# Hand-over from the in-edge pass to the out-edge pass: the first two out groups' loads, one-hot matrices and carried columns prepared earlier, with scratch areas rearranged

A Trainium2 kernel in raw Bass, reviewed for correctness before it was run.

## The reference

~~~python
import numpy as np
import jax
import jax.numpy as jnp
def _softmax(x, axis=-1):
    return jax.nn.softmax(x, axis=axis)
def _gelu(x):
    return jax.nn.gelu(x, approximate=True)
def _silu(x):
    return jax.nn.silu(x)
def _sigmoid(x):
    return jax.nn.sigmoid(x)
def _layernorm(x, axis=-1, eps=1e-05):
    m = jnp.mean(x, axis=axis, keepdims=True)
    v = jnp.var(x, axis=axis, keepdims=True)
    return (x - m) / jnp.sqrt(v + eps)
def _scatter_add(tgt, idx, src, axis=0):
    return tgt.at[idx].add(src)
def _segment_sum(src, seg, n):
    return jax.ops.segment_sum(src, seg, n)
kernel_name = 'mk_gnn_resnorm_d2_gnn_r8_118ed0'
def setup_inputs(seed: int=0):
    np.random.seed(seed)
    _w = jnp.asarray
    def _rec_inputs():
        import jax
        import jax.numpy as jnp
        _gk = jax.random.key(seed)
        x = -0.0002117 + 1 * jax.random.normal(jax.random.fold_in(_gk, 1), (6250, 256), jnp.float32)
        _s = jax.random.randint(jax.random.fold_in(_gk, 2), (50000,), 0, 6250, jnp.int32)
        _d = jax.random.randint(jax.random.fold_in(_gk, 3), (50000,), 0, 6250, jnp.int32)
        _loop = jnp.arange(6250, dtype=jnp.int32)
        src = jnp.concatenate([_s, _d, _loop])
        dst = jnp.concatenate([_d, _s, _loop])
        _o = jnp.argsort(dst, stable=True)
        src = src[_o]
        dst = dst[_o]
        edge_weight = jax.random.uniform(jax.random.fold_in(_gk, 13), (106250,), jnp.float32, 0.0, 0.999998)
        edge_weight_n2 = jax.random.uniform(jax.random.fold_in(_gk, 14), (106250,), jnp.float32, 0.0, 0.999998)
        return (x, src, dst, edge_weight, edge_weight_n2)
    x, src, dst, edge_weight, edge_weight_n2 = _rec_inputs()
    def _L0_gnn_setup():
        import jax, jax.numpy as jnp
        import numpy as np
        N_NODES = 12500
        N_EDGES = 100000
        DIM = 256
        EPS = 1e-05
        key = jax.random.key(seed)
        ks = jax.random.split(key, 12)
        H = DIM
        s = 1.0 / np.sqrt(H)
        s2 = 1.0 / np.sqrt(2 * H)
        return {'feat': jax.random.normal(ks[0], (N_NODES, DIM), dtype=jnp.float32), 'src': jax.random.randint(ks[1], (N_EDGES,), 0, N_NODES, dtype=jnp.int32), 'dst': jax.random.randint(ks[2], (N_EDGES,), 0, N_NODES, dtype=jnp.int32), 'iw': jax.random.uniform(ks[3], (N_EDGES,), dtype=jnp.float32), 'ow': jax.random.uniform(ks[4], (N_EDGES,), dtype=jnp.float32), 'gamma': jnp.ones((DIM,), jnp.float32), 'beta': jnp.zeros((DIM,), jnp.float32), 'W_in': jax.random.uniform(ks[5], (H, H), jnp.float32, -s, s), 'b_in': jax.random.uniform(ks[6], (H,), jnp.float32, -s, s), 'W_out': jax.random.uniform(ks[7], (H, H), jnp.float32, -s, s), 'b_out': jax.random.uniform(ks[8], (H,), jnp.float32, -s, s), 'W_x2i': jax.random.uniform(ks[9], (2 * H, 2 * H), jnp.float32, -s2, s2), 'b_x2i': jax.random.uniform(ks[10], (2 * H,), jnp.float32, -s2, s2), 'W_h2h': jax.random.uniform(ks[11], (H, 2 * H), jnp.float32, -s, s)}
    _L0_gnn_all = _L0_gnn_setup()
    _L0_gnn_in = {k: v for k, v in _L0_gnn_all.items() if k in ('gamma', 'beta', 'W_in', 'b_in', 'W_out', 'b_out', 'W_x2i', 'b_x2i', 'W_h2h')}
    del _L0_gnn_all
    def _L1_gnn_setup():
        import jax, jax.numpy as jnp
        import numpy as np
        N = 12500
        E = 400000
        F_IN = 256
        F_OUT = 256
        def _spmm(edge_index, edge_weight, x, n):
            dst, src = (edge_index[0], edge_index[1])
            msg = edge_weight[:, None] * x[src]
            return jax.ops.segment_sum(msg, dst, num_segments=n)
        key = jax.random.key(seed)
        k1, k2, k3, k4, k5 = jax.random.split(key, 5)
        feature = jax.random.normal(k1, (N, F_IN), dtype=jnp.float32)
        edge_index = jax.random.randint(k2, (2, E), 0, N)
        edge_weight = jax.random.uniform(k3, (E,), dtype=jnp.float32)
        stdv = 1.0 / np.sqrt(F_OUT)
        weight = jax.random.uniform(k4, (F_IN, F_OUT), dtype=jnp.float32, minval=-stdv, maxval=stdv)
        bias = jax.random.uniform(k5, (F_OUT,), dtype=jnp.float32, minval=-stdv, maxval=stdv)
        return {'feature': feature, 'edge_weight': edge_weight, 'weight': weight, 'bias': bias, 'edge_index': edge_index, 'mode': 2}
    _L1_gnn_all = _L1_gnn_setup()
    _L1_gnn_in = {k: v for k, v in _L1_gnn_all.items() if k in ('weight', 'bias')}
    del _L1_gnn_all
    return {'x': x, 'src': src, 'dst': dst, 'edge_weight': edge_weight, 'edge_weight_n2': edge_weight_n2, 'L0_gnn_gamma': _L0_gnn_in['gamma'], 'L0_gnn_beta': _L0_gnn_in['beta'], 'L0_gnn_W_in': _L0_gnn_in['W_in'], 'L0_gnn_b_in': _L0_gnn_in['b_in'], 'L0_gnn_W_out': _L0_gnn_in['W_out'], 'L0_gnn_b_out': _L0_gnn_in['b_out'], 'L0_gnn_W_x2i': _L0_gnn_in['W_x2i'], 'L0_gnn_b_x2i': _L0_gnn_in['b_x2i'], 'L0_gnn_W_h2h': _L0_gnn_in['W_h2h'], 'L1_gnn_weight': _L1_gnn_in['weight'], 'L1_gnn_bias': _L1_gnn_in['bias']}
def reference(x, src, dst, edge_weight, edge_weight_n2, L0_gnn_gamma, L0_gnn_beta, L0_gnn_W_in, L0_gnn_b_in, L0_gnn_W_out, L0_gnn_b_out, L0_gnn_W_x2i, L0_gnn_b_x2i, L0_gnn_W_h2h, L1_gnn_weight, L1_gnn_bias):
    import jax
    import jax.numpy as jnp
    def _L0_gnn_ref(feat, src, dst, iw, ow, gamma, beta, W_in, b_in, W_out, b_out, W_x2i, b_x2i, W_h2h):
        import jax, jax.numpy as jnp
        import numpy as np
        N_NODES = 12500
        N_EDGES = 100000
        DIM = 256
        EPS = 1e-05
        N = feat.shape[0]
        num_steps = 1
        mean = jnp.mean(feat, axis=0)
        var = jnp.var(feat, axis=0)
        h = (feat - mean) * jax.lax.rsqrt(var + EPS) * gamma + beta
        for _ in range(num_steps):
            feat_in = h @ W_in + b_in
            feat_out = h @ W_out + b_out
            a_in = jax.ops.segment_sum(feat_in[src] * iw[:, None], dst, num_segments=N)
            a_out = jax.ops.segment_sum(feat_out[dst] * ow[:, None], src, num_segments=N)
            a = jnp.concatenate((a_in, a_out), axis=1)
            xi = a @ W_x2i + b_x2i
            hh = h @ W_h2h
            i_i, i_n = jnp.split(xi, 2, axis=1)
            h_i, h_n = jnp.split(hh, 2, axis=1)
            input_gate = jax.nn.sigmoid(i_i + h_i)
            new_gate = jnp.tanh(i_n + h_n)
            h = new_gate + input_gate * (h - new_gate)
        return h
    def _L1_gnn_ref(feature, edge_weight, weight, bias, edge_index, mode):
        import jax, jax.numpy as jnp
        import numpy as np
        N = 12500
        E = 400000
        F_IN = 256
        F_OUT = 256
        def _spmm(edge_index, edge_weight, x, n):
            dst, src = (edge_index[0], edge_index[1])
            msg = edge_weight[:, None] * x[src]
            return jax.ops.segment_sum(msg, dst, num_segments=n)
        if mode in (1, 2):
            feature = feature - jnp.mean(feature, axis=0, keepdims=True)
        if mode == 2:
            std = jnp.std(feature, axis=0, ddof=1) + 0.0001
            feature = feature / std
        support = _spmm(edge_index, edge_weight, feature, feature.shape[0])
        output = support @ weight
        return output + bias
    edge_index = jnp.stack([src, dst])
    x = _layernorm(x + _L0_gnn_ref(x, src, dst, edge_weight, edge_weight_n2, L0_gnn_gamma, L0_gnn_beta, L0_gnn_W_in, L0_gnn_b_in, L0_gnn_W_out, L0_gnn_b_out, L0_gnn_W_x2i, L0_gnn_b_x2i, L0_gnn_W_h2h), axis=-1)
    x = _layernorm(x + _L1_gnn_ref(x, edge_weight, L1_gnn_weight, L1_gnn_bias, edge_index, 2), axis=-1)
    return x
_drawn_inputs = setup_inputs
def setup_inputs(seed=0):
    import zlib
    import numpy as np
    out = dict(_drawn_inputs(seed))
    spreads = {'L0_gnn_gamma': (1.0, 0.2), 'L0_gnn_beta': (0.0, 0.1)}
    factors = {'L0_gnn_b_x2i': 8.0}
    for name, (base, spread) in spreads.items():
        noise = np.random.default_rng([zlib.crc32(name.encode()), seed]).standard_normal(out[name].shape)
        drawn = base * np.exp(spread * noise) if base else spread * noise
        out[name] = jnp.asarray(drawn.astype(out[name].dtype))
    for name, factor in factors.items():
        out[name] = (out[name] * factor).astype(out[name].dtype)
    return out
~~~

## The kernel before

This version passed the check below.

Parts that the change does not touch are left out, as marked.

~~~python
import concourse.bass as bass
import concourse.mybir as mybir
from contextlib import ExitStack
P = 128
N, D, E = 6250, 256, 106250
NT = -(-N // P)
NTP = NT + 1
FULL = N // P
TAIL = N - FULL * P
CPG = 4
GE = CPG * P
NG = -(-(E // GE + NT) // 8) * 8
NG_PLAIN = -(-(-(-E // GE)) // 8) * 8
NC = NG * CPG
NM = NG_PLAIN * CPG
NX = NC - NM
UR = 256
NU = E // UR + NT
RW = 4
SUMS = 258
MW = 260
MROWS = NU * UR + NG * GE - E
SPAN = 6
SPANS = FULL // SPAN
FIRST = 20
GATES = 3
RING = 4
LAST_ROWS = 11
LAST_HOTS = 6
LAST_SUMS = 3
NCH = -(-(E // P + NT) // (4 * CPG)) * 4 * CPG
DEST_BITS = 10
EPS = 1e-5
F32 = mybir.dt.float32
I32 = mybir.dt.int32
ALU = mybir.AluOpType
ACT = mybir.ActivationFunctionType
AX = mybir.AxisListType
# ... lines 39 to 59 left out
def gnn_program(nc, x, src, dst, edge_weight, edge_weight_n2, gamma, beta, w_in, b_in, w_out, b_out,
                w_x2i, b_x2i, w_h2h, w_l1, b_l1, out):
    ctx = ExitStack()
    with ctx:
        def sb(name, shape, dt=F32):
            return ctx.enter_context(nc.sbuf_tensor(name, shape, dt))
        def dram(name, shape, dt=F32):
            return nc.dram_tensor(name, shape, dt, kind="Internal").ap()
        class Semaphores(dict):
            def __missing__(self, name):
                self[name] = ctx.enter_context(nc.semaphore(name))
                return self[name]
        S = Semaphores()
# ... lines 73 to 82 left out
        X_AT = RING * CPG * MW + 2 * NC
        work = sb("work", [P, X_AT + 4160])
        def area(at, shape, dt=F32):
            n = 1
            for d in shape:
# ... lines 88 to 94 left out
        flat_c = node_c[:, :, :].rearrange("p t d -> p (t d)")
        def part_c(k, n=1):
            return flat_c[:, k * NC:(k + n) * NC]
        win, mask, scan, rank, half_win, half_unit, upper_half, win_b = (part_c(k) for k in range(8))
# ... lines 99 to 125 left out
        ident, ones, upper = sb("ident", [P, P]), sb("ones", [P, P]), sb("upper", [P, P])
        iota = sb("iota", [P, P])
        iota_w = sb("iota_w", [P, NTP])
        iota_u = flat_c[:, 12 * NC:12 * NC + NU]
        iota_c = part_c(8)[:, 0:2 * NU]
        row_f = part_c(9)[0:1, 0:NU]
        pcol = sb("pcol", [P, 1])
        cnt, ends, starts = sb("cnt", [P, NTP]), sb("ends", [P, NTP]), sb("starts", [P, NTP])
        alig, aligi = sb("alig", [P, NTP]), sb("aligi", [P, NTP], I32)
        basew, diag = sb("basew", [P, NTP]), sb("diag", [P, NTP])
        endcol = sb("endcol", [P, 1])
        aligc, endsc = part_c(10)[:, 0:NTP], part_c(10)[:, NTP:2 * NTP]
        aligci = part_c(11)[:, 0:NTP].bitcast(I32)
        endcol_c, spare_col = sb("endcol_c", [P, 1]), sb("spare_col", [P, 1])
        chunk_wins = sb("chunk_wins", [1, NCH // 4], I32)
        two_dests = sb("two_dests", [1, NU // 2], I32)
        dlow, dhigh = sb("dlow", [P, 2]), sb("dhigh", [P, 2])
        dlowi, dwini = sb("dlowi", [P, 2], I32), sb("dwini", [P, 2], I32)
        wide, widest = sb("wide", [P, 2]), sb("widest", [P, 1])
        flag = sb("flag", [1, 1], I32)
        low_tab = sb("low_tab", [1, NG], I32)
        low_two = sb("low_two", [1, NG // 2], I32)
        four_wins = sb("four_wins", [1, NU // 4], I32)
        wins_f = part_c(11)[0:1, P:P + NU // 4]
        pair_row = sb("pair_row", [1, NU // 2], I32)
        fill_row, flat_row = sb("fill_row", [1, NTP], I32), sb("flat_row", [1, 1], I32)
        zeros = sb("zeros", [P, 1, MW])
        stage = sb("stage", [P, RING, CPG], I32)
        bn6, mv, rstd = sb("bn6", [P, 2, 6]), sb("mv", [P, 4, 2]), sb("rstd", [P, 4, 1])
        mv_all, rstd_all = kept[:, 0:2 * NT].rearrange("p (t k) -> p t k", k=2), kept[:, 2 * NT:3 * NT]
        big = area(0, [RING, CPG, MW])
        hot_at = RING * CPG * MW
        hot = area(hot_at, [2, CPG, P])
        hot_b = [area(hot_at + 1024 + k * GE, [CPG, P]) for k in range(2)] + [v.rearrange("p (a b) -> p a b", b=P) for v in (bio_b, bx_b)]
        hot_w = area(hot_at + 1024, [2, CPG, P])
        hot_ahead = area(hot_at + 4928, [GE])
        tab = area(hot_at + 2048, [2, D])
        place_b = area(hot_at + 2560, [2, GE])
        extra = hot_at + 3584
        cx, cg, ct = (area(extra + a, [n]) for a, n in ((0, D), (D, 3 * D), (4 * D, D)))
        pair = area(hot_at + 2048, [RING, 4, MW])
        gates_in = columns[:, 8 * D:8 * D + GATES * 4 * D].rearrange("p (k n) -> p k n", k=GATES)
        ub, gb = area(2048, [2, 2 * D]), area(3072, [2, 2 * D])
        st = area(hot_at, [2, 4, P])
        node_rows = area(hot_at + 2048, [2, D])
        result = area(0, [2 * RING, D])
        xn, hn = area(hot_at + 1024, [2, D]), area(hot_at + 1536, [2, D])
        shifted = area(hot_at + 1024, [2, 2 * D])
        mean_t = area(hot_at + 2048, [2, P])
        last_hot = [hot[:, k, :, :] for k in range(2)] + [area(hot_at + 2304 + k * GE, [CPG, P]) for k in range(LAST_HOTS - 2)]
        last_rows = [big[:, k, :, 0:D] for k in range(RING)] + [area(hot_at + 2304 + (LAST_HOTS - 2) * GE, [CPG, D])] + [
            columns[:, 4 * NU + k * CPG * D:4 * NU + (k + 1) * CPG * D].rearrange("p (j d) -> p j d", d=D)
            for k in range(LAST_ROWS - RING - 1)]
        xs, xt = area(X_AT, [RING, 2 * D]), area(X_AT + 3904, [D])
        shift_t, bio_t, w_t = area(X_AT + 2048, [2, P]), area(X_AT + 2304, [4, P]), area(X_AT + 2880, [8, P])
        const_row = xs[0:1, 2:4, :]
        in_sums = node_a[:, :, :].rearrange("p t d -> p (t d)").rearrange("p (k n) -> p k n", k=2)
        low_tiles = NTP // 2
        in_w_row = flat_c[0:1, low_tiles * MW:low_tiles * MW + NTP * P]
        in_w = sb("in_w", [P, NT])
        neg_mean = in_w
        const_b = area(0, [2, 2 * D])
        def hot_flat(h):
            return hot[:, h, :, :].rearrange("p a b -> p (a b)")
        def halves(v):
            return v.rearrange("p (k n) -> p k n", k=2)
        def bank(name, n=1):
            return ctx.enter_context(nc.psum_tensor(name, [P, n * 2 * D], F32))
        banks23, banks67 = bank("ps23", 2), bank("ps67", 2)
        ps = [bank("ps0"), bank("ps1")] + [banks23[:, k * 2 * D:(k + 1) * 2 * D] for k in range(2)] + [bank("ps4"), bank("ps5")]
        ps += [banks67[:, k * 2 * D:(k + 1) * 2 * D] for k in range(2)]
        unit, picked = banks23[:, 0:NM], banks67[:, 0:NM]
        numbers_in, numbers_out, rows_out = banks67[:, NM:NM + P], ps[5][:, 0:P], ps[5][:, P:P + 1]
        def tile_of(table, t, d=D):
            return table[:, bass.ds(t, 1), 0:d].rearrange("p o d -> p (o d)")
        def row_view(v):
            return v.rearrange("(o n) -> o n", o=1)
        edges = ((src, raw_si, "ends_loaded"), (dst, raw_di, "ends_loaded"),
                 (edge_weight, raw[2], "weight_loaded"), (edge_weight_n2, raw[3], "weight_loaded"))
        PLAIN, ALL = NG_PLAIN // RING, NG // RING
        PAIRS = NU // 2
        def pairs_of(g):
            done = [(n * PAIRS + RING * (PLAIN - FIRST) - 1) // (RING * (PLAIN - FIRST)) for n in (g - RING * FIRST, g + 1 - RING * FIRST)]
            return list(range(max(done[0], 0), min(done[1], PAIRS)))
        PACKED = NTP // 2
        LOW_BITS, WIN_BITS = 13, 6
        RANKED = 14
        CLEARED = 2 * NTP // 5
        LAST = NCH // CPG
        LAST_TURNS = LAST // RING
        LOADS_W = 11 * 16
        STATS = FULL // 2 + 1
        SUMMED = FULL // (2 * RING)
        SQUARED = SUMMED + 1 + FULL // 4
        SHIFTS = SQUARED + 5
        XPAIRS = FULL // 2
        X_SHIFT = 1 + XPAIRS // RING
        PREP = RANKED
        BATCHES = -(-NT // RING)
# ... lines 225 to 228 left out
        def _(sp):
# ... lines 230 to 249 left out
            sp.dma_start(group_row.rearrange("(h g) -> g h", h=2), dlowi[:, :],
                         allow_slow_non_contiguous=True).then_inc(S["low_tabs"], 16)
            sp.dma_start(place_row.rearrange("(h g q) -> g h q", h=2, q=GE),
                         raw_place.rearrange("p (h q) -> p h q", h=2)).then_inc(S["places_stored"], 16)
            sp.wait_ge(S["low_tabs"], 16)
            sp.dma_start(low_tab[:, :], row_view(group_row)).then_inc(S["low_tabs"], 16)
            sp.wait_ge(S["places_stored"], 16)
            sp.wait_ge(S["low_tabs"], 32)
            def x_load(q, s):
                sp.dma_start(xs[:, s, :].rearrange("p (t d) -> p t d", t=2),
                             x[2 * q * P:(2 * q + 2) * P, :].rearrange("(t p) d -> p t d", p=P)).then_inc(S[f"xs_loaded{s}"], 16)
            sp.dma_start(xt[0:TAIL, :], x[FULL * P:N, :]).then_inc(S["xt_loaded"], 16)
            for q in range(XPAIRS):
                need(sp, S["x_used"], q - RING + 1)
                x_load(q, q % RING)
            for q in range(XPAIRS):
                need(sp, S["x_used"], XPAIRS - RING + q + 1 if q < RING else 0)
                need(sp, S["x_sq_used"], q - RING + 1)
                x_load(q, q % RING)
            sp.wait_ge(S["rows_ready"], 1)
            for w in range(NTP):
                r = nc.sync.value_load(fill_row[0:1, w:w + 1], min_val=0, max_val=NU * UR)
                sp.dma_start(messages[bass.ds(r, UR), :].rearrange("(p j) c -> p j c", p=P),
                             zeros[:, :, :].broadcast_to([P, UR // P, MW])).then_inc(S["zero_rows"], 16)
            sp.wait_ge(S["const_made"], 1)
            sp.dma_start(const_rows.rearrange("(o k) n -> o (k n)", o=1), const_row.rearrange("p k n -> p (k n)")).then_inc(S["const_moved"], 16)
            sp.wait_ge(S["const_moved"], 16)
            sp.wait_ge(S["prep_mm"], 4)
            sp.dma_start(cx, x[0:P, :]).then_inc(S["cx_loaded"], 16)
            def out_loads(g, s):
                need(sp, S["out_mm"], g - 1)
                r = nc.sync.value_load(low_tab[0:1, bass.ds(g, 1)], min_val=0, max_val=N - P)
                sp.dma_start(tab[:, s % 2, :], x[bass.ds(r, P), :]).then_inc(S[f"out_load{s % 2}"], 16)
                sp.dma_start(place_b[:, s % 2, :],
                             row_view(place_row[bass.ds(g * GE, GE)]).broadcast_to([P, GE])).then_inc(S[f"out_load{s % 2}"], 16)
            def out_turn(i, first=False):
                for s in range(RING):
                    out_loads(RING * i + s, s)
                    if first and s == 1:
                        sp.wait_ge(S["slots_ready"], 1)
                        sp.dma_start(in_w_row.rearrange("p (k d) -> p k d", d=D),
                                     zeros[0:1, :, 0:D].broadcast_to([1, NTP * P // D, D])).then_inc(S["row_cleared"], 16)
                    if s == 2 and is_tile(i):
                        sp.wait_ge(S["c_h"], i + 1)
                        sp.wait_ge(S["c_turned"], i + 1)
                        if isinstance(i, int) and i + 1 == FULL:
                            sp.dma_start(cx[0:TAIL, :], x[FULL * P:N, :]).then_inc(S["cx_loaded"], 16)
                        elif is_tile(i + 1):
                            sp.dma_start(cx, x[bass.ds((i + 1) * P, P), :]).then_inc(S["cx_loaded"], 16)
                    if s == 3 and is_tile(i):
                        sp.wait_ge(S["c_sum"], i + 1)
                        sp.dma_start(gate_rows[bass.ds(i * P, P), :], cg).then_inc(S["c_stored"], 16)
            out_turn(0, first=True)
            with sp.Fori(1, FULL - 1) as i:
                out_turn(i)
            for i in range(FULL - 1, PLAIN):
                out_turn(i)
            with sp.If(general):
                with sp.Fori(PLAIN, ALL) as i:
                    for s in range(RING):
                        out_loads(RING * i + s, s)
            sp.wait_ge(S["w_summed"], 1)
            sp.dma_start(weight_rows.rearrange("(o t) p -> o (t p)", o=1), in_w_row[:, 0:NT * P]).then_inc(S["row_moved"], 16)
# ... lines 313 to 340 left out
            sp.dma_start(const_b.rearrange("p k n -> p (k n)"),
                         const_rows.rearrange("(o k) n -> o (k n)", o=1).broadcast_to([P, 4 * D])).then_inc(S["const_moved"], 16)
            def x1_store(k, n=SPAN):
                sp.wait_ge(S["x1_made"], k * SPAN + n)
# ... lines 345 to 372 left out
        def _(pool):
# ... lines 374 to 385 left out
            nc.gpsimd.iota(iota_w[:, :], [[1, NTP]], base=0, channel_multiplier=0,
                           allow_small_or_imprecise_dtypes=True).then_inc(S["constants"], 2)
            pool.wait_ge(S["flagged"], 1)
            general = nc.gpsimd.value_load(flag[0:1, 0:1], min_val=0, max_val=1)
# ... lines 390 to 458 left out
        def _(act):
# ... lines 460 to 487 left out
            def x_square(q, s, p=P, n=2):
                act.wait_ge(S["x_shifted"], q + 1)
                act.sem_inc(S["may"], 1)
                nc.scalar.activation(xs[0:p, s, 0:n * D], xs[0:p, s, 0:n * D], ACT.Square).then_inc(S["x_sq"], 1)
            def in_scale(i, s):
                act.wait_ge(S[f"in_rows{s}"], (i + 1) * 16 * CPG)
# ... lines 494 to 520 left out
            def weights_turned():
                act.wait_ge(S["prep_mm"], 1)
                nc.scalar.activation(w_t[:, 0:4, :], ps[3][:, :].rearrange("p (k n) -> p k n", k=4), ACT.Copy)
                nc.scalar.activation(w_t[:, 4:8, :], ps[0][:, :].rearrange("p (k n) -> p k n", k=4), ACT.Copy).then_inc(S["prep_out"], 1)
            def biases_turned():
                act.wait_ge(S["prep_mm"], 2)
                nc.scalar.activation(bio_t, ps[1][:, :].rearrange("p (k n) -> p k n", k=4), ACT.Copy).then_inc(S["prep_out"], 1)
            def constants():
                act.wait_ge(S["prep_mm"], 3)
                act.wait_ge(S["x_sq_used"], XPAIRS + 1)
                for k in range(2):
                    last = nc.scalar.activation(const_row[:, k, :], ps[2 * k][0:1, :], ACT.Copy)
                last.then_inc(S["const_made"], 1)
            for n, step in ((2, weights_turned), (3, biases_turned), (4, constants)):
                for s in range(RING):
# ... lines 536 to 542 left out
            def out_messages(i, s):
                g = RING * i + s
                act.wait_ge(S["out_mm"], g + 1)
                need(act, S[f"sent{s}"], i * 16 * CPG)
                act.sem_inc(S["may"], 1)
# ... lines 548 to 551 left out
                last.then_inc(S["out_msg"], 1)
            def out_turn(i, tiles, first=False):
                for s in range(RING):
                    if not (first and s < 2):
# ... lines 556 to 660 left out
        def _(pe):
            pe.wait_ge(S["constants"], 5)
            pe.wait_ge(S["widest"], 1)
            nc.tensor.matmul(ps[6][:, 0:1], ones[:, :], widest[:, :], start=True, stop=True).then_inc(S["widest"], 1)
            def place_sums(ready, done):
                pe.wait_ge(ready, 1)
                nc.tensor.matmul(ps[6][:, 0:NTP], upper[:, :], cnt[:, :], start=True, stop=True)
                nc.tensor.matmul(ps[6][:, P:P + NTP], ones[:, :], cnt[:, :], start=True, stop=True).then_inc(done, 1)
            pe.wait_ge(S["flagged"], 1)
            general = nc.tensor.value_load(flag[0:1, 0:1], min_val=0, max_val=1)
# ... lines 671 to 699 left out
            def in_mm(i, s):
# ... lines 701 to 708 left out
                last.then_inc(S["in_mm"], 1)
            def in_turn(i, after=None):
                for s in range(RING):
                    in_mm(i, s)
                    if after:
                        after(i, s)
            def x_sum(i, s):
                pe.wait_ge(S[f"xs_loaded{s}"], 16 * i)
                nc.tensor.matmul(ps[0][:, :], ones[:, :], xs[:, s, :], start=isinstance(i, int) and s == 0, stop=False).then_inc(S["x_used"], 1)
            def x_square_sum(i, s):
                pe.wait_ge(S["x_sq"], RING * (i - X_SHIFT) + s - 1)
                nc.tensor.matmul(ps[1][:, :], ones[:, :], xs[:, (s - 2) % RING, :], start=isinstance(i, int) and i == X_SHIFT and s == 2,
                                 stop=False).then_inc(S["x_sq_used"], 1)
            def first_square_sums(i, s):
                if s >= 2:
                    x_square_sum(i, s)
            def last_square_sums(i, s):
                if s < 2:
                    x_square_sum(i, s)
                elif s == 2:
                    pe.wait_ge(S["x_sq"], XPAIRS + 1)
                    nc.tensor.matmul(ps[1][:, 0:D], ones[0:TAIL, :], xs[0:TAIL, 0, 0:D], start=False, stop=True).then_inc(S["x_sq_used"], 1)
            in_turn(0)
            in_turn(1, x_sum)
            with pe.Fori(2, 1 + XPAIRS // RING) as i:
                in_turn(i, x_sum)
            pe.wait_ge(S["xt_loaded"], 16)
            nc.tensor.matmul(ps[0][:, 0:D], ones[0:TAIL, :], xt[0:TAIL, :], start=False, stop=True).then_inc(S["x_sum"], 1)
            in_turn(X_SHIFT, first_square_sums)
            def tile_sums():
# ... lines 739 to 741 left out
                nc.tensor.matmul(ps[3][0:1, 0:2 * D], ones[0:NT, 0:1], scan[0:NT, 0:2 * D], start=True, stop=True)
                nc.tensor.matmul(ps[0][0:1, 0:NCH - 2 * D], ones[0:NT, 0:1], scan[0:NT, 2 * D:NCH], start=True, stop=True).then_inc(S["place_sums"], 1)
            for i in range(X_SHIFT + 1, RANKED - 1):
                in_turn(i, x_square_sum)
# ... lines 746 to 757 left out
            def shift_products():
# ... lines 759 to 763 left out
                for to, c in ((ps[3], 0), (ps[0], D)):
                    for k in range(2):
                        for m in range(2):
                            last = nc.tensor.transpose(to[:, (2 * k + m) * P:(2 * k + m + 1) * P],
                                                       wio[:, k, c + m * P:c + (m + 1) * P], ident[:, :])
                last.then_inc(S["prep_mm"], 1)
            def turn_biases():
                pe.wait_ge(S["biases"], 1)
                for k in range(4):
                    last = nc.tensor.transpose(ps[1][:, k * P:(k + 1) * P], bio_b[:, k * P:(k + 1) * P], ident[:, :])
                last.then_inc(S["prep_mm"], 1)
            def weight_products(c):
                for k in range(2):
                    for m in range(2):
                        last = nc.tensor.matmul(ps[1 + 2 * k][:, :], w_t[:, 4 * c + 2 * k + m, :], wx[:, 2 * c + m, :], start=m == 0, stop=m == 1)
                last.then_inc(S["prep_mm"], 1)
            def constants_and_in():
                pe.wait_ge(S["prep_out"], 2)
# ... lines 782 to 789 left out
            for i in range(RANKED, FIRST - 1):
                in_turn(i)
                if i in prep:
                    prep[i]()
            for s in range(RING - 1):
                in_mm(FIRST - 1, s)
            def out_mm(g, h, hots=None):
                pe.wait_ge(S["out_hot"], g + 1)
                need(pe, S["out_msg"], g - 1)
                hots = hot_flat(h) if hots is None else hots
                for j in range(CPG):
                    b = ps[2 * h + j // 2]
                    last = nc.tensor.matmul(b[:, (j % 2) * D:(j % 2 + 1) * D], hots[:, j * P:(j + 1) * P],
                                            tab[:, h, :], start=True, stop=True)
                last.then_inc(S["out_mm"], 1)
            def out_turn(i, tiles, first=False):
                for s in range(RING):
                    g, h = RING * i + s, s % 2
                    if not (first and s < 2):
                        out_mm(g, h)
                    if s % 2:
                        pe.wait_ge(S["w_hot"], g + 1)
                        pe.wait_ge(S["out_carried"], g + 1)
                        need(pe, S["w_added"], g - 1)
                        for k in range(2):
                            for j in range(CPG):
                                last = nc.tensor.matmul(ps[4][0:1, k * P:(k + 1) * P], big[:, s - 1 + k, j, D + 1:D + 2], hot_w[:, k, j, :],
                                                        start=j == 0, stop=j == CPG - 1)
                            last.then_inc(S["w_mm"], 1)
                    if s == 0 and tiles:
                        pe.wait_ge(S["cx_loaded"], (i + 1) * 16)
                        need(pe, S["c_out"], i)
                        for k in range(2):
                            last = nc.tensor.transpose(ps[6][:, k * P:(k + 1) * P], cx[:, k * P:(k + 1) * P], ident[:, :])
                        last.then_inc(S["c_turned"], 1)
                    if s == 1 and tiles:
                        pe.wait_ge(S["c_out"], i + 1)
                        need(pe, S["c_sum"], i)
                        for k in range(2):
                            last = nc.tensor.matmul(ps[7][:, :], ct[:, k * P:(k + 1) * P], wh[:, k, :], start=k == 0, stop=k == 1)
                        last.then_inc(S["c_mm"], 1)
            out_mm(0, 0)
            out_mm(1, 1, hot_ahead)
            in_mm(FIRST - 1, RING - 1)
            out_turn(0, True, first=True)
            with pe.Fori(1, NT) as i:
                out_turn(i, True)
            for i in range(NT, PLAIN):
                out_turn(i, False)
            with pe.If(general):
                with pe.Fori(PLAIN, ALL) as i:
                    out_turn(i, False)
            def back_mm(q, k):
                pe.wait_ge(S["back_hot"], q + 1)
                for u in range(2):
                    need(pe, S["back_added"], 2 * q + u - 3)
                    for j in range(2):
                        last = nc.tensor.matmul(ps[2 * (k % 2) + u][:, 0:SUMS], hot_b[k][:, 2 * u + j, :],
                                                pair[:, k, 2 * u + j, 0:SUMS], start=j == 0, stop=j == 1)
                    last.then_inc(S["back_mm"], 1)
            back_mm(0, 0)
            for g in range(RING * FIRST, NG_PLAIN):
                in_mm(g // RING, g % RING)
                for q in pairs_of(g):
                    if q:
                        back_mm(q, q % RING)
                if g == RING * (FIRST + 8):
                    pe.wait_ge(S["row_moved"], 32)
                    nc.tensor.transpose(ps[6][:, 0:NT], upper[0:NT, :], ident[0:NT, 0:NT]).then_inc(S["w_turned"], 1)
            with pe.If(general):
                with pe.Fori(PLAIN, ALL) as i:
                    in_turn(i)
            def gates_step(t, s):
                if is_tile(t):
# ... lines 864 to 880 left out
            def last_x1_sum():
                nc.tensor.matmul(ps[6][:, 0:D], ones[0:TAIL, :], node_c[0:TAIL, FULL, 0:D], start=False, stop=True).then_inc(S["x1_sum"], 1)
            def pair_sum(k, s, first=False):
                pe.wait_ge(S["x1_sq"], k + 1)
                nc.tensor.matmul(ps[7][:, :], ones[:, :], shifted[:, s, :], start=first, stop=False).then_inc(S["x1_sq_used"], 1)
            def last_pair_sum(k, s):
                pe.wait_ge(S["x1_sq"], k + 1)
                nc.tensor.matmul(ps[7][:, 0:D], ones[0:TAIL, :], shifted[0:TAIL, s, 0:D], start=False, stop=True).then_inc(S["x1_sq_used"], 1)
            def second_turn(i, after=None):
                for s in range(RING):
# ... lines 891 to 936 left out
        def _(dve):
            link = Chain(dve, S["dve_chain"])
            V = nc.vector
# ... lines 940 to 1098 left out
            def x_shift(i, s):
                def run():
                    dve.wait_ge(S[f"xs_loaded{s}"], 16 * (i - X_SHIFT + XPAIRS // RING + 1))
                    mean = mean_b[:, :].rearrange("p (o d) -> p o d", o=1).broadcast_to([P, 2, D])
                    v = xs[:, s, :].rearrange("p (t d) -> p t d", t=2)
                    V.tensor_tensor(v, v, mean, ALU.subtract).then_inc(S["x_shifted"], 1)
                return run
            def x_shift_last():
                dve.wait_ge(S["x_sq_used"], XPAIRS - RING + 1)
                V.tensor_tensor(xs[0:TAIL, 0, 0:D], xt[0:TAIL, :], mean_b[0:TAIL, :], ALU.subtract).then_inc(S["x_shifted"], 1)
            def x_variance():
                dve.wait_ge(S["x_sq_used"], XPAIRS + 1)
                mean_of(scale_b, ps[1])
                dve.sem_inc(S["x_var"], 1)
# ... lines 1113 to 1125 left out
            def add_biases():
                dve.wait_ge(S["prep_mm"], 1)
                V.tensor_tensor(bio_b, bio_b, ps[1][:, :], ALU.add)
                V.tensor_tensor(bx_b, bx_b, ps[2][:, :], ALU.add)
# ... lines 1130 to 1133 left out
            def scale_product(c):
                dve.wait_ge(S["prep_mm"], 3 + c)
                for k in range(2):
                    last = V.tensor_scalar(wx[:, 2 * c + k, :], ps[1 + 2 * k][:, :], dev[:, k:k + 1], None, ALU.mult)
# ... lines 1138 to 1148 left out
            def add_in(g, s, low):
# ... lines 1150 to 1152 left out
                V.tensor_tensor(o, o, halves(ps[4 + s % 2][:, 0:D]), ALU.add).then_inc(S["in_added"], 1)
            def in_turn(i, beside=(), first=False, last=False, between=None, numbers=numbers_in):
                for s in range(RING):
                    g = RING * i + s
# ... lines 1157 to 1219 left out
            RANKS_X = 3 * (X_SHIFT - 1)
# ... lines 1221 to 1295 left out
            for i in range(X_SHIFT, RANKED - 1):
                k = RANKS_X + 2 * (i - X_SHIFT)
                ranks = [step for n in range(k, min(k + 2, PACKED)) for step in rank_steps(n)]
                ranks = ranks + [lambda: None] * (2 * RING - len(ranks))
                in_turn(i, in_order([step for s in range(RING) for step in ranks[2 * s:2 * s + 2] + [x_shift(i, s)] + apart.get(i, [lambda: None] * RING)[s:s + 1]]))
            x_shift_last()
            none = lambda: None
            b0, b1 = base_steps(0), base_steps(1)
            in_turn(RANKED - 1, [unit_tiles, column_tiles, unit_places, b1[1], none, b0[0], b0[2], b1[2], none, b0[1], b1[0], none])
            x_variance()
            prep = {PREP: x_affine, PREP + 1: keep_affine, PREP + 2: add_biases, PREP + 4: lambda: scale_product(0), PREP + 5: lambda: scale_product(1)}
            for i in range(RANKED, FIRST - 1):
                lo, hi = ((PACKED - 2) * n // (FIRST - 1 - RANKED) for n in (FIRST - 1 - i, FIRST - 2 - i))
                in_turn(i, in_order([step for k in range(PACKED - lo, PACKED - hi) for step in base_steps(k)]), between=prep.get(i))
            def turn_slots(link, a, r, m, h):
                link(V.tensor_copy(a, r))
                V.tensor_scalar(m, a, P - 1, 1, ALU.bitwise_and, ALU.logical_shift_left)
                V.tensor_scalar(h, a, 7, 1, ALU.logical_shift_right, ALU.bitwise_and)
                link(V.tensor_scalar(a, a, ~(UR - 1), None, ALU.bitwise_and))
                link(V.tensor_tensor(m, m, h, ALU.bitwise_or))
                link(V.tensor_tensor(a, a, m, ALU.bitwise_or))
            def main_slots(lo, hi):
                turn_slots(link, slot[:, lo:hi], rank[:, lo:hi], mask_i[:, lo:hi], scan_i[:, lo:hi])
            def first_slots():
                dve.wait_ge(S["base_chain"], 3 * PACKED + 1)
                dve.wait_ge(S["weights_copied"], 4)
                main_slots(0, RING * CPG)
                dve.sem_inc(S["slots_ready"], 1)
            in_turn(FIRST - 1, [none, none, first_slots, none], last=True, between=prep.get(FIRST - 1))
            def add_weights(i, s):
                g = RING * i + s
                lows = two_lows(i, s)
                dve.wait_ge(S["w_mm"], g + 2)
                for k in range(2):
                    need(dve, S["w_added"], g + k)
                    o = in_w_row[:, bass.ds(lows[k], P)]
                    V.tensor_tensor(o, o, ps[4][0:1, k * P:(k + 1) * P], ALU.add).then_inc(S["w_added"], 1)
            def out_hots(i, s, numbers=numbers_out, hots=None):
                g, h = RING * i + s, s % 2
                dve.wait_ge(S[f"out_load{h}"], (2 * i + s // 2 + 1) * 32)
                need(dve, S["out_mm"], g - 1)
                if numbers is numbers_out:
                    V.tensor_tensor(hot_flat(h)[:, 0:GE], place_b[:, h, :], rows_out.broadcast_to([P, GE]), ALU.is_equal).then_inc(S["out_hot"], 1)
                else:
                    V.tensor_scalar(hot_flat(h) if hots is None else hots, place_b[:, h, :], pcol[:, :], None, ALU.is_equal).then_inc(S["out_hot"], 1)
                need(dve, S[f"sent{s}"], i * 16 * CPG)
                dve.sem_inc(S["may"], 1)
                V.tensor_copy(big[:, s, :, D:D + RW], carried[:, bass.ds(g * CPG, CPG), :])
                V.tensor_copy(stage[:, s, :], slot[:, bass.ds(g * CPG, CPG)]).then_inc(S["out_carried"], 1)
                need(dve, S["w_mm"], g - 1)
                V.tensor_tensor(hot_w[:, h, :, :], numbers.rearrange("p (o n) -> p o n", o=1).broadcast_to([P, CPG, P]),
                                place[:, bass.ds(g * CPG, CPG)].rearrange("p (c o) -> p c o", o=1).broadcast_to([P, CPG, P]),
                                ALU.is_equal).then_inc(S["w_hot"], 1)
            def out_turn(i, tiles, first=False):
                for s in range(RING):
                    g, h = RING * i + s, s % 2
                    if not (isinstance(i, int) and i == 0 and s < 2):
                        out_hots(i, s)
                    if s == 2:
                        add_weights(i, 0)
                    elif s == 0 and not first:
                        add_weights(i - 1, 2)
                    if s == 0 and tiles:
                        chain = Chain(dve, S["c_chain"], i)
                        dve.wait_ge(S["cx_loaded"], (i + 1) * 16)
                        need(dve, S["c_stored"], i * 16)
                        row = cg[:, 2 * D:3 * D]
                        chain(V.tensor_tensor(row, cx, scale_b[:, :], ALU.mult))
                        V.tensor_tensor(row, row, mean_b[:, :], ALU.add).then_inc(S["c_h"], 1)
                    if s == 2 and tiles:
                        dve.wait_ge(S["c_mm"], i + 1)
                        V.tensor_tensor(cg[:, 0:2 * D], ps[7][:, :], bx_b, ALU.add).then_inc(S["c_sum"], 1)
            out_hots(0, 0, iota[:, :])
            out_hots(0, 1, iota[:, :], hot_ahead)
            in_end(FIRST)
            dve.wait_ge(S["in_added"], RING * FIRST)
            V.tensor_copy(rows_out, pcol[:, :])
            link(V.tensor_copy(numbers_out, iota[:, :]))
            dve.wait_ge(S["row_cleared"], 16)
            out_turn(0, True, first=True)
            main_slots(RING * CPG, NM)
            with dve.Fori(1, NT) as i:
                out_turn(i, True)
            n = PLAIN - NT
            for i in range(n):
                V.memset(node_c[:, i * low_tiles // n:(i + 1) * low_tiles // n, :], 0.0).then_inc(S["sums_zeroed"], 1)
                out_turn(NT + i, False)
            add_weights(PLAIN - 1, 2)
            with dve.If(general):
                sub = Chain(dve, S["re_base"], 2 * NTP)
                code, free = (bio_b[:, k * NX:(k + 1) * NX].bitcast(I32) for k in range(2))
                win_x, m = ps[6][:, 0:NX], bio_b[:, NX:2 * NX]
                sub(V.tensor_copy(code, rest_code))
                sub(V.tensor_scalar(free, code, 10, None, ALU.logical_shift_right))
                sub(V.tensor_copy(win_x, free))
# ... lines 1391 to 1398 left out
                turn_slots(Chain(dve, S["re_base"], 4 * NTP + 7), slot[:, NM:NC], rest_code, code, free)
                out_turn(PLAIN, False, first=True)
                with dve.Fori(PLAIN + 1, ALL) as i:
                    out_turn(i, False)
# ... lines 1403 to 1473 left out
            dve.sem_inc(S["sums_done"], 1)
            dve.wait_ge(S["const_moved"], 32)
            def stats(y, t, s):
                dve.wait_ge(S["e_y"], t + 1)
# ... lines 1478 to 1682 left out
_INS = ["x", "src", "dst", "edge_weight", "edge_weight_n2", "L0_gnn_gamma", "L0_gnn_beta", "L0_gnn_W_in",
        "L0_gnn_b_in", "L0_gnn_W_out", "L0_gnn_b_out", "L0_gnn_W_x2i", "L0_gnn_b_x2i", "L0_gnn_W_h2h",
        "L1_gnn_weight", "L1_gnn_bias"]
def kernel(**inputs):
# ... lines 1687 to 1692 left out
    for name in _INS:
        a = _np.ascontiguousarray(inputs[name])
        arrays[f"in_{name}"] = a
        args.append(nc.dram_tensor(f"in_{name}", a.shape, _mybir.dt.from_np(a.dtype), kind="ExternalInput").ap())
    args.append(nc.dram_tensor("out_0", (N, D), _mybir.dt.float32, kind="ExternalOutput").ap())
# ... lines 1698 to 1701 left out
~~~

## The change

The change shortens the stall where the tensor engine switches from in-edge sums to out-edge products. SP loads the first two out groups' node rows and places as soon as the x-square sums release the `xs` area. The vector engine then builds both groups' one-hots inside its last in turn, right after `scale_product(1)`. Both one-hots go to a widened `hot_ahead` over the spent `w_t`, and `const_row` moves to row 0 of `part_c(8)` so that the early loads do not overwrite it.

~~~diff
--- before.py
+++ after.py
@@ -157,9 +157,9 @@
         hot_at = RING * CPG * MW
         hot = area(hot_at, [2, CPG, P])
         hot_b = [area(hot_at + 1024 + k * GE, [CPG, P]) for k in range(2)] + [v.rearrange("p (a b) -> p a b", b=P) for v in (bio_b, bx_b)]
         hot_w = area(hot_at + 1024, [2, CPG, P])
-        hot_ahead = area(hot_at + 4928, [GE])
+        hot_ahead = area(hot_at + 4928, [2, GE])
         tab = area(hot_at + 2048, [2, D])
         place_b = area(hot_at + 2560, [2, GE])
         extra = hot_at + 3584
         cx, cg, ct = (area(extra + a, [n]) for a, n in ((0, D), (D, 3 * D), (4 * D, D)))
@@ -177,9 +177,9 @@
             columns[:, 4 * NU + k * CPG * D:4 * NU + (k + 1) * CPG * D].rearrange("p (j d) -> p j d", d=D)
             for k in range(LAST_ROWS - RING - 1)]
         xs, xt = area(X_AT, [RING, 2 * D]), area(X_AT + 3904, [D])
         shift_t, bio_t, w_t = area(X_AT + 2048, [2, P]), area(X_AT + 2304, [4, P]), area(X_AT + 2880, [8, P])
-        const_row = xs[0:1, 2:4, :]
+        const_row = part_c(8)[0:1, :].rearrange("p (k n) -> p k n", k=2)
         in_sums = node_a[:, :, :].rearrange("p t d -> p (t d)").rearrange("p (k n) -> p k n", k=2)
         low_tiles = NTP // 2
         in_w_row = flat_c[0:1, low_tiles * MW:low_tiles * MW + NTP * P]
         in_w = sb("in_w", [P, NT])
@@ -270,22 +270,26 @@
             for w in range(NTP):
                 r = nc.sync.value_load(fill_row[0:1, w:w + 1], min_val=0, max_val=NU * UR)
                 sp.dma_start(messages[bass.ds(r, UR), :].rearrange("(p j) c -> p j c", p=P),
                              zeros[:, :, :].broadcast_to([P, UR // P, MW])).then_inc(S["zero_rows"], 16)
-            sp.wait_ge(S["const_made"], 1)
-            sp.dma_start(const_rows.rearrange("(o k) n -> o (k n)", o=1), const_row.rearrange("p k n -> p (k n)")).then_inc(S["const_moved"], 16)
-            sp.wait_ge(S["const_moved"], 16)
-            sp.wait_ge(S["prep_mm"], 4)
-            sp.dma_start(cx, x[0:P, :]).then_inc(S["cx_loaded"], 16)
             def out_loads(g, s):
                 need(sp, S["out_mm"], g - 1)
                 r = nc.sync.value_load(low_tab[0:1, bass.ds(g, 1)], min_val=0, max_val=N - P)
                 sp.dma_start(tab[:, s % 2, :], x[bass.ds(r, P), :]).then_inc(S[f"out_load{s % 2}"], 16)
                 sp.dma_start(place_b[:, s % 2, :],
                              row_view(place_row[bass.ds(g * GE, GE)]).broadcast_to([P, GE])).then_inc(S[f"out_load{s % 2}"], 16)
+            sp.wait_ge(S["x_sq_used"], XPAIRS + 1)
+            for s in range(2):
+                out_loads(s, s)
+            sp.wait_ge(S["const_made"], 1)
+            sp.dma_start(const_rows.rearrange("(o k) n -> o (k n)", o=1), const_row.rearrange("p k n -> p (k n)")).then_inc(S["const_moved"], 16)
+            sp.wait_ge(S["const_moved"], 16)
+            sp.wait_ge(S["prep_mm"], 4)
+            sp.dma_start(cx, x[0:P, :]).then_inc(S["cx_loaded"], 16)
             def out_turn(i, first=False):
                 for s in range(RING):
-                    out_loads(RING * i + s, s)
+                    if not (first and s < 2):
+                        out_loads(RING * i + s, s)
                     if first and s == 1:
                         sp.wait_ge(S["slots_ready"], 1)
                         sp.dma_start(in_w_row.rearrange("p (k d) -> p k d", d=D),
                                      zeros[0:1, :, 0:D].broadcast_to([1, NTP * P // D, D])).then_inc(S["row_cleared"], 16)
@@ -827,10 +831,10 @@
                         need(pe, S["c_sum"], i)
                         for k in range(2):
                             last = nc.tensor.matmul(ps[7][:, :], ct[:, k * P:(k + 1) * P], wh[:, k, :], start=k == 0, stop=k == 1)
                         last.then_inc(S["c_mm"], 1)
-            out_mm(0, 0)
-            out_mm(1, 1, hot_ahead)
+            for h in range(2):
+                out_mm(h, h, hot_ahead[:, h, :])
             in_mm(FIRST - 1, RING - 1)
             out_turn(0, True, first=True)
             with pe.Fori(1, NT) as i:
                 out_turn(i, True)
@@ -1320,9 +1324,8 @@
                 dve.wait_ge(S["base_chain"], 3 * PACKED + 1)
                 dve.wait_ge(S["weights_copied"], 4)
                 main_slots(0, RING * CPG)
                 dve.sem_inc(S["slots_ready"], 1)
-            in_turn(FIRST - 1, [none, none, first_slots, none], last=True, between=prep.get(FIRST - 1))
             def add_weights(i, s):
                 g = RING * i + s
                 lows = two_lows(i, s)
                 dve.wait_ge(S["w_mm"], g + 2)
@@ -1364,10 +1367,13 @@
                         V.tensor_tensor(row, row, mean_b[:, :], ALU.add).then_inc(S["c_h"], 1)
                     if s == 2 and tiles:
                         dve.wait_ge(S["c_mm"], i + 1)
                         V.tensor_tensor(cg[:, 0:2 * D], ps[7][:, :], bx_b, ALU.add).then_inc(S["c_sum"], 1)
-            out_hots(0, 0, iota[:, :])
-            out_hots(0, 1, iota[:, :], hot_ahead)
+            def out_ahead():
+                prep[FIRST - 1]()
+                for s in range(2):
+                    out_hots(0, s, iota[:, :], hot_ahead[:, s, :])
+            in_turn(FIRST - 1, [none, none, first_slots, none], last=True, between=out_ahead)
             in_end(FIRST)
             dve.wait_ge(S["in_added"], RING * FIRST)
             V.tensor_copy(rows_out, pcol[:, :])
             link(V.tensor_copy(numbers_out, iota[:, :]))
~~~

## The check

The check is the build for the chip, then a run in the instruction-level simulator with its race detector on. The run must end, and the outputs must be finite and agree with the reference within bounds. The ways it can end:

A. it passes
B. a data race: two accesses to the same memory (SBUF, PSUM or DRAM) that nothing orders, a PSUM bank conflict among them
C. a semaphore race: a wait that different increments can meet, or an increment or clear that is not ordered with a wait and can change what the wait sees
D. deadlock or hang: instructions wait on each other for ever, whether the build finds the cycle, the simulator stops, or the run times out
E. NaN or inf turns up in an output or on the way
F. wrong values: finite, but they differ from the reference by more than the check allows
G. a read of memory that was never written or still holds another tile's data, or an access out of bounds
H. the build refuses the kernel: no space, an operand or instruction that the hardware rules do not allow, or a check of the builder such as low-precision accumulation
I. the chip stops the program with an error

## The review, before the run

**Areas.** X_AT = 6208 and hot_at = 4160. `hot_ahead` [2, GE] is 9088..10112, exactly `w_t` (X_AT+2880, 8·128) and just short of `xt` at 10112. `out_ahead` first runs `prep[FIRST - 1]` = `scale_product(1)`, which waits `prep_mm` ≥ 4, so all weight products have read `w_t`. Safe.

**Early loads.** `tab` is 6208..6720 and `place_b` is 6720..7744, so they lie over `xs[0..2]`. SP waits `x_sq_used` ≥ XPAIRS+1 = 25, which is 24 pair sums plus the tail. The last `xs` readers shown are finished.

**const_row.** 2·512 = 1024 = NC, so the shape fits `part_c(8)`. It overlaps `iota_c`, whose likely reader is `column_ends` in turn 12. ACT writes it only after `prep_mm` ≥ 3, behind that work. It also lies inside `in_w_row` (6500..12900), but SP clears that row only after `const_moved` ≥ 16. Safe.

**Counts.** `out_load0` and `out_load1` still receive 32 each for groups 0 and 1. `out_turn(0, first=True)` skips those two on SP, PE and DVE. SP's early loads need nothing from turn 19, and `out_ahead` waits on other engines only through `prep_mm` and `out_load` (plus whatever `need` skips at 0). No cycle appears.

**ps[0] and ps[2].** `constants()` on ACT reads them. Formerly `out_mm(0)` was behind `const_made` through SP's loads; that path is gone. What remains is ACT's program order: `constants` at PREP+4 = 18, then `in_scale(19, ·)`, which `in_mm(76)` presumably awaits. It is probably still ordered.

**slot, carried, stage.** `out_hots` copies `slot` and `carried`, made ready by `first_slots` in step s = 2 of the same turn. `between` must run after that step. Its position is not shown, which leaves a second doubt.

**ps[4], least trusted.** `add_in` reads `ps[4 + s % 2][:, 0:D]`; group 78 (turn 19, s = 2) reads ps[4]. In PE's `out_turn(0, first=True)` at s = 1, the weight sums write `ps[4][0:1, k * P:(k + 1) * P]`, columns 0..255 of partition 0. The waits before that write are `w_hot` ≥ 2 and `out_carried` ≥ 2; `need(pe, S["w_added"], g - 1)` is at 0.

Before the change, both counts came from `out_hots` calls standing after the whole `in_turn(FIRST - 1, ...)`. The add of group 79 had to be left to `in_end(FIRST)`, because PE runs `in_mm(79)` only after the two `out_mm`. The add of 78 was thus in the turn, and `w_hot` ≥ 2 implied that it had read ps[4].

Now both `out_hots` run in `between`, inside the turn. Group 0 had to leave `hot[0]`, the buffer of group 78, which indicates that `in_mm(78)` is not known to be finished there. Hence add 78 comes after `between`, and `w_hot` reaches 2 without it.

No other wait shown covers the gap. `in_mm(79)` writes ps[5], and with two banks it needs only the adds through 77. `out_mm(0)` and `out_mm(1)` wait on `out_hot`. The `cx_loaded` wait leads to SP, `const_moved` and `prep_mm`, and `c_out` is awaited only after the weight matmuls. So DVE's read of ps[4] and PE's write have no order. In time the read probably comes first, so the values might survive, but a detector that follows semaphores reports the pair. By the Trainium skill's PSUM page, two engines on one bank and quadrant at once is also a hardware collision.

**Other banks.** ps[1] and ps[3] are read by `scale_product(1)` before `out_hot` on the same engine. ps[7] with `numbers_in` is covered, because `in_mm(79)` needs its one-hot first. Numerics are unchanged.

Chances: A 0.25, B 0.62, C 0.02, D 0.03, E 0.01, F 0.03, G 0.03, H 0.01, I 0.00.

Forecast: B

## The result

The version failed with a data race.

~~~text
PsumBankConflict: PSUM bank conflict (core 0): PE WRITE(ps4) and the earlier DVE READ(ps4) both use PSUM bank 6, partitions 0-31, and nothing orders them: the earlier instruction is DVE instruction #594 and engine PE is only synchronized with DVE instructions through #593. Two engines may not access one 2048-byte PSUM bank within the same 32-partition quadrant at the same time, reads included and whether or not their bytes overlap (here partitions 0-127 on DVE and 0-0 on PE): the bank is one single-ported RAM per partition and the hardware does not arbitrate. On trn2 the NEFF runs to completion and NRT reports TRAINIUM_NC_ERROR_TYPE_PSUM_COLLISION (NRT_EXEC_COMPLETED_WITH_ERR, code 1004), a colliding read can return corrupted data and a colliding Activation or DVE write is mostly dropped; measured for every pairing of a PE write, an Activation read or write and a DVE read or write in one block, clean across quadrants and across banks. Order the two with a semaphore wait, or put them on different banks. (neuron-cc's scheduler fences such pairs, in a pass concourse does not run; Tile serializes the accesses to each PSUM bank.)
Prior Instruction I-27277 : DVE TensorTensor out=[dt.float32@node_a_set:R[DVE_tmp_27282][[12800, 128], [6400, 2], [1, 128]]] in=[dt.float32@node_a_set:R[DVE_tmp_27282][[12800, 128], [6400, 2], [1, 128]], dt.float32@ps4_set:[[512, 128], [1, 256]]] op=AluOpType.add  update:S[in_added]++1
Current Instruction I-18915 :  PE Matmult wait:S[out_carried]>=2 out=[dt.float32@ps4_set:[[512, 1], [1, 128]]] in=[dt.float32@work_set+5184:[[10368, 128], [1, 128]], dt.float32@work_set+257:[[10368, 128], [1, 1]]] start_tensor_calc=True stop_tensor_calc=False tile_size=(128, 32) tile_position=(0, 0) 
~~~

## The repair

A later version passed the same check. Against the failing version:

~~~diff
--- before.py
+++ after.py
@@ -808,18 +808,20 @@
                 last.then_inc(S["out_mm"], 1)
             def out_turn(i, tiles, first=False):
                 for s in range(RING):
                     g, h = RING * i + s, s % 2
                     if not (first and s < 2):
                         out_mm(g, h)
                     if s % 2:
                         pe.wait_ge(S["w_hot"], g + 1)
                         pe.wait_ge(S["out_carried"], g + 1)
+                        if first and s == 1:
+                            pe.wait_ge(S["in_added"], RING * FIRST)
                         need(pe, S["w_added"], g - 1)
                         for k in range(2):
                             for j in range(CPG):
                                 last = nc.tensor.matmul(ps[4][0:1, k * P:(k + 1) * P], big[:, s - 1 + k, j, D + 1:D + 2], hot_w[:, k, j, :],
                                                         start=j == 0, stop=j == CPG - 1)
                             last.then_inc(S["w_mm"], 1)
                     if s == 0 and tiles:
                         pe.wait_ge(S["cx_loaded"], (i + 1) * 16)
                         need(pe, S["c_out"], i)
~~~

## Why

**The two instructions.** The PE instruction waits on `S[out_carried]>=2`, starts a sum and writes 128 columns of partition 0 of ps4. Its operands sit at work+5184 and work+257. Since hot_at = 4·4·260 = 4160, 5184 is hot_at + 1024, the start of `hot_w`. 257 is D+1 in slot 0 of `big`. This is therefore the first weight matmul of `out_turn(0, True, first=True)`, at s = 1, k = 0, j = 0.

The DVE instruction reads 256 columns of ps4 and increments `in_added`. That is `V.tensor_tensor(o, o, halves(ps[4 + s % 2][:, 0:D]), ALU.add)` for an even s.

**Which add it is.** In turn FIRST-1 = 19 the even steps are groups 76 and 78. PE's products for 78 go to the bank that 76 used, and they stand before this matmul in PE's code. An unordered read by add 76 should have been reported there first. That leaves group 78.

**How the order was lost.** At s = 1 the waits before the write are `w_hot` ≥ 2 and `out_carried` ≥ 2; `need(pe, S["w_added"], g - 1)` asks for 0. Neither names the `in_added` semaphore of the reader.

In the earlier version both counts were reached by `out_hots(0, 0, ...)` and `out_hots(0, 1, ...)`, placed after the whole of `in_turn(FIRST - 1, ...)`. That version passed, so add 78 stood before them, and `w_hot` ≥ 2 carried the order by DVE program order.

The change calls both from `out_ahead`, passed as `between=out_ahead`. The second `w_hot` increment, on the last instruction of `out_hots`, now precedes add 78. The tool says the read is DVE #594 and that PE is synchronized only through #593. That fits #593 being the one-hot of group 79, which `in_mm(79)` needs first, and the add standing directly behind it.

The message's bank 6 is ps4's own: banks23 and banks67 take 0-3, ps0 and ps1 take 4 and 5. No aliasing is needed. The DVE read covers partitions 0-127 and the PE write partition 0, so the bytes overlap as well as the bank.

**The repair.** `if first and s == 1:` and `pe.wait_ge(S["in_added"], RING * FIRST)` make PE wait for 80 increments, one per group 0..79. Add 78 is among them, so the reader has finished before the write.

This cures the fault, because it waits on the reader itself. It does not lock. PE issues `in_mm(FIRST - 1, RING - 1)`, group 79, before `out_turn(0, ...)`. DVE waits for the same 80 after `in_end(FIRST)`, before its first `add_weights`. The repair has no other lines.

The wider `hot_ahead`, the new `const_row` and SP's early loads remain in the passing version and did not cause the message.

**Not settled.** The body of `in_turn` is left out, so the exact place of `between` is inferred. Add 79, which reads ps[5], is also covered by the wait. A wait for 79 might be enough for ps4; not run.

## On a chip

By the Trainium skill's PSUM page, a PE write and a VectorE read in one bank and quadrant at the same time raise `PSUM_COLLISION` (status 1004), and the read can return wrong data. If the write came wholly first, the code shows that partition 0's sums for the group would be overwritten before they were added. Whether the two overlap on a chip is not shown; in the tool's run the read was the earlier one.

## The review in hindsight

The review named the fault and the letter. The deciding step was to ask what `w_hot` ≥ 2 had implied before the move and what it implied after: "Hence add 78 comes after `between`, and `w_hot` reaches 2 without it." It then went through PE's other waits (`out_hot`, `cx_loaded`, the bank of group 79) and found none that reached the add.

The place of `between` was not visible. The review inferred it from group 0 being moved out of `hot[0]`, which meant that group 78's matmuls were not known to be finished there. The tool's #593 and #594 agree with that. Its guess that "In time the read probably comes first" also matches the message, which calls the read the earlier instruction.

Its other two doubts were left open with "probably" and "a second doubt": the ACT reads of ps[0] and ps[2], and `first_slots` before `between`. The later version, which leaves those parts as they were, passed, so neither was a fault that the check reports.

## What to carry to other kernels

When a producer's instructions move earlier on an engine, list every wait on the semaphores they increment. For each, ask which older instructions of that engine the count used to imply by program order and no longer does.
For a PSUM bank that passes from one phase to the next, find the wait that covers the old phase's last reader; a wait on that reader's own semaphore does not lean on where other instructions stand. The order should be checked by bank and 32-partition quadrant, even where the new write touches a single partition.
